# Reordering of the attention prologue across SP, PE, ACT, DVE and Pool, and a move of the FFN bound computation to Pool

A Trainium2 kernel in raw Bass, reviewed for correctness before it was run.

## The reference

~~~python
import numpy as np
import jax
import jax.numpy as jnp
def _softmax(x, axis=-1):
    return jax.nn.softmax(x, axis=axis)
def _gelu(x):
    return jax.nn.gelu(x, approximate=True)
def _silu(x):
    return jax.nn.silu(x)
def _sigmoid(x):
    return jax.nn.sigmoid(x)
def _layernorm(x, axis=-1, eps=1e-05):
    m = jnp.mean(x, axis=axis, keepdims=True)
    v = jnp.var(x, axis=axis, keepdims=True)
    return (x - m) / jnp.sqrt(v + eps)
def _scatter_add(tgt, idx, src, axis=0):
    return tgt.at[idx].add(src)
def _segment_sum(src, seg, n):
    return jax.ops.segment_sum(src, seg, n)
kernel_name = 'mk_seq_postln_d1_jaxref_r4_80ed1f'
def setup_inputs(seed: int=0):
    np.random.seed(seed)
    _w = jnp.asarray
    def _L0_attn_setup():
        import jax, jax.numpy as jnp
        import numpy as np
        N_HEADS = 16
        WINDOW = 128
        EPS = 1e-06
        NEG_INF = -1e+30
        def _l2norm(t):
            n = jnp.sqrt(jnp.sum(t * t, axis=-1, keepdims=True))
            return t / jnp.maximum(n, EPS)
        key = jax.random.key(seed)
        ks = jax.random.split(key, 5)
        B, T, D = (2, 512, 256)
        scale = 1.0 / np.sqrt(D)
        return {'x': jax.random.normal(ks[0], (B, T, D), dtype=jnp.float32), 'Wq': jax.random.normal(ks[1], (D, D), dtype=jnp.float32) * scale, 'Wk': jax.random.normal(ks[2], (D, D), dtype=jnp.float32) * scale, 'Wv': jax.random.normal(ks[3], (D, D), dtype=jnp.float32) * scale, 'Wo': jax.random.normal(ks[4], (D, D), dtype=jnp.float32) * scale}
    _L0_attn_in = _L0_attn_setup()
    def _L0_ffn_setup():
        import jax, jax.numpy as jnp
        import numpy as np
        def _binarize(w):
            alpha = jax.lax.stop_gradient(jnp.mean(jnp.abs(w), axis=1, keepdims=True))
            bw = alpha * jnp.sign(w)
            return w + jax.lax.stop_gradient(bw - w)
        key = jax.random.key(seed)
        k1, k2, k3, k4, k5 = jax.random.split(key, 5)
        D, H = (256, 1024)
        x = jax.random.normal(k1, (64, 196, D), dtype=jnp.float32)
        w1 = jax.random.normal(k2, (H, D), dtype=jnp.float32) * 0.02
        b1 = jax.random.normal(k3, (H,), dtype=jnp.float32) * 0.02
        w2 = jax.random.normal(k4, (D, H), dtype=jnp.float32) * 0.02
        b2 = jax.random.normal(k5, (D,), dtype=jnp.float32) * 0.02
        return {'x': x, 'w1': w1, 'b1': b1, 'w2': w2, 'b2': b2}
    _L0_ffn_in = _L0_ffn_setup()
    _d = {'L0_attn_x': _L0_attn_in['x'], 'L0_attn_Wq': _L0_attn_in['Wq'], 'L0_attn_Wk': _L0_attn_in['Wk'], 'L0_attn_Wv': _L0_attn_in['Wv'], 'L0_attn_Wo': _L0_attn_in['Wo'], 'L0_ffn_w1': _L0_ffn_in['w1'], 'L0_ffn_b1': _L0_ffn_in['b1'], 'L0_ffn_w2': _L0_ffn_in['w2'], 'L0_ffn_b2': _L0_ffn_in['b2']}
    _x0 = _d['L0_attn_x']
    _d['L0_attn_x'] = jax.random.normal(jax.random.fold_in(jax.random.key(seed), 1), (1, 4096, 256), dtype=_x0.dtype)
    del _x0
    return _d
def reference(L0_attn_x, L0_attn_Wq, L0_attn_Wk, L0_attn_Wv, L0_attn_Wo, L0_ffn_w1, L0_ffn_b1, L0_ffn_w2, L0_ffn_b2):
    def _L0_attn_ref(x, Wq, Wk, Wv, Wo):
        import jax, jax.numpy as jnp
        import numpy as np
        N_HEADS = 16
        WINDOW = 128
        EPS = 1e-06
        NEG_INF = -1e+30
        def _l2norm(t):
            n = jnp.sqrt(jnp.sum(t * t, axis=-1, keepdims=True))
            return t / jnp.maximum(n, EPS)
        B, T, D = x.shape
        H, hd = (N_HEADS, D // N_HEADS)
        def proj(W):
            return jnp.einsum('btd,ed->bte', x, W).reshape(B, T, H, hd).transpose(0, 2, 1, 3)
        q = _l2norm(proj(Wq))
        k = _l2norm(proj(Wk))
        v = proj(Wv)
        attn = jnp.einsum('bhqd,bhkd->bhqk', q, k)
        pos = jnp.arange(T)
        rel = pos[None, :] - pos[:, None]
        mask = (rel < 0) | (rel >= WINDOW)
        base = jnp.linspace(0.0, 1.0, H, dtype=x.dtype)
        slopes = jnp.power(jnp.asarray(2.0, x.dtype), -(8.0 * base))
        alibi = -jnp.abs(rel).astype(x.dtype)[None, :, :] * slopes[:, None, None]
        bias = jnp.where(mask[None, :, :], jnp.asarray(NEG_INF, x.dtype), alibi)
        attn = jax.nn.softmax(attn + bias[None], axis=-1)
        out = jnp.einsum('bhqk,bhkd->bhqd', attn, v)
        out = out.transpose(0, 2, 1, 3).reshape(B, T, D)
        return jnp.einsum('btd,ed->bte', out, Wo)
    def _L0_ffn_ref(x, w1, b1, w2, b2):
        import jax, jax.numpy as jnp
        import numpy as np
        def _binarize(w):
            alpha = jax.lax.stop_gradient(jnp.mean(jnp.abs(w), axis=1, keepdims=True))
            bw = alpha * jnp.sign(w)
            return w + jax.lax.stop_gradient(bw - w)
        bw1 = _binarize(w1)
        h = jnp.einsum('bsd,hd->bsh', x, bw1) + b1
        h = jax.nn.gelu(h, approximate=False)
        bw2 = _binarize(w2)
        out = jnp.einsum('bsh,dh->bsd', h, bw2) + b2
        return out
    x = L0_attn_x
    x = _layernorm(x + _L0_attn_ref(x, L0_attn_Wq, L0_attn_Wk, L0_attn_Wv, L0_attn_Wo), axis=-1)
    x = _layernorm(x + _L0_ffn_ref(x, L0_ffn_w1, L0_ffn_b1, L0_ffn_w2, L0_ffn_b2), axis=-1)
    return x
_drawn_inputs = setup_inputs
def setup_inputs(seed=0):
    import zlib
    import numpy as np
    out = dict(_drawn_inputs(seed))
    spreads = {}
    factors = {'L0_ffn_b1': 8.0, 'L0_ffn_b2': 2.923}
    for name, (base, spread) in spreads.items():
        noise = np.random.default_rng([zlib.crc32(name.encode()), seed]).standard_normal(out[name].shape)
        drawn = base * np.exp(spread * noise) if base else spread * noise
        out[name] = jnp.asarray(drawn.astype(out[name].dtype))
    for name, factor in factors.items():
        out[name] = (out[name] * factor).astype(out[name].dtype)
    return out
~~~

## The kernel before

This version passed the check below.

Parts that the change does not touch are left out, as marked.

~~~python
import math
from contextlib import ExitStack
import numpy as np
import concourse.bass as bass
from concourse import mybir
F32 = mybir.dt.float32
F16 = mybir.dt.float16
I32 = mybir.dt.int32
ALU = mybir.AluOpType
ACT = mybir.ActivationFunctionType
AX = mybir.AxisListType
P = 128
D = 256
DC = D // P
T = 4096
NB = T // P
H = 16
HD = D // H
XS = 4
CH = 4
NC = H // CH
HID = 1024
HC = HID // P
GB = 4
NG = NB // GB
LATE = 20
Y_SCALE = 2.0 ** 11
NORM_EPS = 1e-6
LN_EPS = 1e-5
QK_SCALE = 2.0 ** 10
FADE_ZERO = 72
SLOPES = [2.0 ** (-8.0 * h / (H - 1)) for h in range(H)]
NORM_OPS = 6
WARM = 8
WARM_AGAIN = 6
HEAD = 3
EARLY = 5
OWN_AT, NEAR_AT = (2, 3, 4, 5), (0, 1)
def head_of(c, hp, t):
    return CH * c + 2 * t + hp
SLOTS = [head_of(c, hp, t) for c in range(NC) for hp in range(2) for t in range(2)]
WO_SLOTS = [SLOTS[CH * (2 * half + k) + m] for k in range(DC) for m in range(CH) for half in range(2)]
# ... lines 43 to 47 left out
HIDDEN_BANKS = (2, 3, 4, 5, 6, 2, 3, 4, 7, 5, 6, 2, 3, 4, 7, 5)
FIRST_BANKS = (0, 2, 3, 4, 5, 6, 2, 3)
FIRST_BY_ACT = tuple(range(HC))
# ... lines 51 to 67 left out
def build(nc, x, xT, wqkvT, woT, w1, w1T, b1c, w2T, b2, out):
    with ExitStack() as ctx:
        def sb(name, shape, dt=F32):
            return ctx.enter_context(nc.sbuf_tensor(name, shape, dt))
        def sem(name):
            return ctx.enter_context(nc.semaphore(name))
# ... lines 74 to 130 left out
        zstats = sb("zstats", [P, 6])
        last_stats = sb("last_stats", [P, 2, 6])
        zmv = sb("zmv", [P, 2, GB, 2])
        zrstd = sb("zrstd", [P, 2, GB])
        shift = sb("shift", [P, 2 * GB])
        fifth_shift = sb("fifth_shift", [P, 2])
        eps = sb("eps", [P, 1])
        ps = ctx.enter_context(nc.psum_tensor("ps", [P, 8, 512], F32))
        QK, VO, SC, OT = (0, 2), 1, 3, 7
        first_values = (ps[:, VO, 0:D],) + tuple(ps[:, OT, D * half:D * half + D] for half in (0, 1, 0, 1))
        rden_in_psum = ps[:, VO, D + 192:D + 192 + H]
        late_rden = ps[:, VO, 0:H]
        parts_in_psum = tuple(ps[:, VO, D + 64 * n:D + 64 * n + 2 * H + 1] for n in range(3))
        def in_psum(i, next3):
            return next3 and (not isinstance(i, int) or i > -HEAD)
        def root_parts(i, next3):
            return parts_in_psum if in_psum(i, next3) else (half[:], nt_a[:], nt_b[:])
        ZBANKS, LAST_ZBANKS = (0, 1, 0, 1), (0, 1, 2, 3)
        LAST_HALVES = 3, 4
# ... lines 150 to 166 left out
        s_done, exp_done, cut_ready = sem("s_done"), sem("exp_done"), sem("cut_ready")
        pv_done, sums_turned = sem("pv_done"), sem("sums_turned")
        rden_done, onorm_done = sem("rden_done"), sem("onorm_done")
        ot_ready, wo_done = sem("ot_ready"), sem("wo_done")
        resid_done, stats_done, aggr_done, ln_seed = (
            sem(n) for n in ("resid_done", "stats_done", "aggr_done", "ln_seed"))
        prep, w2_summed = sem("prep"), sem("w2_summed")
        sgn_ready, bias_ready, means_done = sem("sgn_ready"), sem("bias_ready"), sem("means_done")
        own_cut = sem("own_cut")
        abs_done = sem("abs_done")
        bound_done, bound_turned, bound_max_done, bound_all = (
            sem(n) for n in ("bound_done", "bound_turned", "bound_max_done", "bound_all"))
        y_done, yhi_done, ylo_done, yb_done = (sem(n) for n in ("y_done", "yhi_done", "ylo_done", "yb_done"))
        y_in = [sem("y_in_even"), sem("y_in_odd")]
        late_rooted = sem("late_rooted")
        padded, late_padded = sem("padded"), sem("late_padded")
        h_done, gelu_done, hhi_done, hlo_done = (sem(n) for n in ("h_done", "gelu_done", "hhi_done", "hlo_done"))
        ffn2_done = sem("ffn2_done")
        zscaled, zsum, zstat, zaggr = (sem(n) for n in ("zscaled", "zsum", "zstat", "zaggr"))
# ... lines 186 to 191 left out
        def _(sp):
            def load_block(n, slot):
                count(sp, v_done, n - XS + 1)
                sp.dma_start(xt[:, slot], xT[n]).then_inc(x_in[slot], 16)
                sp.dma_start(resid[:, n, :], x[n]).then_inc(x_in[slot], 16)
            def turn_parts(n, s):
                scored, doubled = (n - 2) * NC, n + 1
                if not isinstance(n, int):
# ... lines 200 to 202 left out
                if isinstance(n, int) and (n < HEAD or n == NB - 1):
                    sp.wait_ge(first_low, n + 1 if n < HEAD else HEAD + 1)
                sp.wait_ge(parts_ready, doubled)
                sp.dma_start_transpose(qkT[:, :, s, :],
                                       parts[:, s % 2].rearrange("p h a d -> p (h a d)")).then_inc(qk_in[s % 2], 16)
            sp.dma_start(wqkv[:, 0, 0:2 * D], wqkvT[:, 0, 0:2 * D]).then_inc(wqk_in[0], 16)
            for n in range(1, XS):
                sp.dma_start(xt[:, n], xT[n]).then_inc(x_in[n], 16)
            sp.dma_start(wqkv[:, :, 2 * D:3 * D], wqkvT[:, :, 2 * D:3 * D]).then_inc(wv_in, 16)
            sp.dma_start(w2_t, w2T).then_inc(w2_in, 16)
            for n in range(HEAD):
                load_block(XS + n, n)
                turn_parts(n, n)
            sp.dma_start(wo[:], woT).then_inc(wo_in, 16)
            turn_parts(3, 3)
            load_block(XS + 3, 3)
            for n in range(2):
                sp.dma_start(resid[:, n, :], x[n]).then_inc(first_resid[0], 16)
            turn_parts(XS, 0)
            for n in range(2, XS):
                sp.dma_start(resid[:, n, :], x[n]).then_inc(first_resid[1], 16)
            load_block(2 * XS, 0)
            for s in range(1, XS):
                turn_parts(XS + s, s)
                load_block(2 * XS + s, s)
            with sp.Fori(0, NB // XS - 5) as t:
                for s in range(XS):
                    turn_parts(t * XS + 2 * XS + s, s)
# ... lines 231 to 279 left out
        def _(pe):
            def scores(i, c, par, slot, both):
                turned, taken = 8 * (i - par) + 16, i * NC + c - 1
                if not isinstance(i, int):
# ... lines 284 to 350 left out
            def project_out(q, par):
                pe.wait_ge(ot_ready, q + 1)
                pe.wait_ge(sums_turned, q + 2)
                for k in range(DC):
                    mm = nc.tensor.matmul(ps[:, OT, D * par:D * par + D], oT[:, par, k, :], wo[:, k, :],
                                          start=(k == 0), stop=(k == DC - 1))
                mm.then_inc(wo_done, 1)
            def project_late(q):
                pe.wait_ge(ot_ready, q + 1)
                pe.wait_ge(v_ready, NB)
                count(pe, resid_done, q if q > NB - 4 else 0)
                for k in range(DC):
# ... lines 363 to 413 left out
            first_value(2)
            for c in range(2):
                scores(1, c, 1, 1, True)
            project_qk(5, 1)
            for c in range(2, NC):
                scores(1, c, 1, 1, True)
            project_qk(6, 2)
            scores(2, 0, 0, 2, True)
            first_value(3)
            for c in range(1, NC):
                scores(2, c, 0, 2, True)
            pe.wait_ge(v_ready, 4)
            for c in range(NC):
                weighted_sum(0, c, 0)
            scores(3, 0, 1, 3, True)
            pe.wait_ge(sums_turned, 1)
            first_value(4)
            for c in range(1, NC):
                scores(3, c, 1, 3, True)
            pe.wait_ge(v_ready, 5)
            for c in range(NC):
                weighted_sum(1, c, 1)
            pe.wait_ge(wo_in, 16)
            with pe.Fori(0, (NB - 12) // XS) as t:
                for n in range(XS):
                    step(t * XS + 4 + n, n)
            def turn_bound():
                pe.wait_ge(bound_done, 1)
                pe.wait_ge(v_ready, NB)
                pe.wait_ge(onorm_done, NB - 3)
                nc.tensor.transpose(turned_at, bound1[:], id32[:]).then_inc(bound_turned, 1)
            def spread_bound():
                pe.wait_ge(bound_max_done, 1)
                nc.tensor.matmul(bound_at, mean_ones[0:1, :], bound_max[:], start=True, stop=True).then_inc(bound_all, 1)
            def hidden(n, k, par):
                bank = hidden_bank(n, k, par)
                if isinstance(n, int) and n == 0:
# ... lines 451 to 453 left out
                    elif k < 6:
                        pe.wait_ge(exp_done, NB * NC - (k < 4))
                    else:
                        pe.wait_ge(hlo_done, FIRST_BANKS.index(bank) + 1)
                elif isinstance(n, int) and n == 1:
# ... lines 459 to 461 left out
                    else:
                        pe.wait_ge(sums_turned, NB)
                else:
                    pe.wait_ge(hlo_done, n * HC + k - bank_age(par * HC + k) + 1)
                if k == 0:
                    pe.wait_ge(y_in[par], (n - par) * 8 + 16)
                for m, (a, c) in enumerate((a, c) for a in range(2) for c in range(DC)):
                    mm = nc.tensor.matmul(ps[:, bank, :], sgn1[:, c, P * k:P * k + P], yT[:, par, a, c, :, :],
                                          start=(m == 0), stop=(m == 2 * DC - 1))
                mm.then_inc(h_done, 1)
            def means():
                pe.wait_ge(w2_summed, 4)
                pe.wait_ge(abs_done, 8)
                nc.tensor.matmul(mean_at, mean_ones[:], w2_sum[:], start=True, stop=True).then_inc(means_done, 1)
            def second(g, b, par, banks=ZBANKS):
                if b < 2 or banks is ZBANKS:
                    count(pe, zscaled, g * GB + b - 1)
                if isinstance(g, int) and g == 0:
                    if b == 0:
                        pe.wait_ge(sgn_ready, 2 * GB)
                        pe.wait_ge(hlo_done, 1)
                    elif b == 1:
# ... lines 484 to 560 left out
        def _(act):
# ... lines 562 to 580 left out
            def double(n, par):
# ... lines 582 to 585 left out
                nc.scalar.activation(parts[:, par, 0:H, 2:4, :], parts[:, par, 0:H, 0:2, :],
                                     ACT.Copy).then_inc(parts_ready, 1)
            def exps(i, c, slot, both=True):
                own, near = OWN_AT[slot], NEAR_AT[slot % 2]
                at = slice(near, own + 1, own - near)
                act.wait_ge(s_done, i * NC + c + 1)
                if c == 0:
                    count(act, pv_done, i - 2)
# ... lines 594 to 600 left out
                nc.scalar.activation(to, scored, ACT.Exp, scale=QK_SCALE ** -2).then_inc(exp_done, 1)
            def step(i, slot, next2=True, next3=True, ln=True, doubled=True, before_rows=None, amid=None, tail=None):
                par = slot % 2
                exps(i, 0, slot)
# ... lines 605 to 621 left out
            def norm_of(i, next3, ln):
                base, cols = norm_base(i, next3), norm_columns(next3, ln)
                if not next3:
                    act.wait_ge(ln_seed, i - 3)
                root(root_parts(i, next3)[0][:, cols], lnx[:, cols], rnorm[:, cols], newton, base, 1)
            def signs2(quarter):
                rows = slice(quarter * HC // GB, quarter * HC // GB + HC // GB)
                act.wait_ge(w2_in, 16)
                nc.scalar.activation(sgn2[:, rows, :], w2_t[:, rows, :], ACT.Sign).then_inc(sgn_ready, 1)
            def signs1(quarter):
                cols = slice(quarter * HID // GB, quarter * HID // GB + HID // GB)
                act.wait_ge(w1t_in, 16 * XS)
                nc.scalar.activation(sgn1[:, :, cols], w1_t[:, :, cols], ACT.Sign).then_inc(sgn_ready, 1)
            act.dma_start(xt[:, 0], xT[0]).then_inc(x_in[0], 16)
            act.dma_start(wqkv[:, 1, 0:2 * D], wqkvT[:, 1, 0:2 * D]).then_inc(wqk_in[1], 16)
            nc.scalar.preload_act_table_set("natural_log_exp_and_others")
            act.wait_ge(layout, 4)
            nc.scalar.activation(fade_parts[:], fade_parts[:], ACT.Exp, scale=-1.0).then_inc(fade_made, 1)
            squares(0, 0)
# ... lines 641 to 647 left out
            norm_of(-1, True, False)
            squares(3, 1)
            signs2(1)
            high_halves(2, 0, first=True)
            norm_of(0, True, False)
            for i in range(3):
                for c in (0, 1):
                    exps(i, c, i, i > 0)
                squares(i + 4, i % 2)
                high_halves(i + 3, 1 - i % 2)
                for c in (2, 3):
                    exps(i, c, i, i > 0)
                norm_of(i + 1, True, False)
            for c in range(NC):
                exps(3, c, 3)
            with act.Fori(0, (NB - LATE) // XS) as t:
                for n in range(XS):
                    step(t * XS + 4 + n, n)
            for n in range(XS):
                step(NB - LATE + 4 + n, n, ln=False)
            def high_y(n, b, par):
                act.wait_ge(y_done, n * GB + b + 1)
                count(act, y_in[par], (n - par) * 8)
                nc.scalar.activation(yparts[:, par, 0, :, b, :], resid4[:, n * GB + b, :, :], ACT.Copy).then_inc(yhi_done, 1)
            def gelu_of(n, k, par):
                act.wait_ge(h_done, n * HC + k + 1)
                bank = ps[:, hidden_bank(n, k, par), :]
                nc.scalar.activation(bank, bank, ACT.Gelu, bias=bias1[:, k:k + 1],
                                     scale=alpha1[:, k:k + 1]).then_inc(gelu_done, 1)
            def high_hidden(n, k, par):
                act.wait_ge(gelu_done, n * HC + k + 1)
                nc.scalar.activation(hid[par][:, 0, k, :], ps[:, hidden_bank(n, k, par), :], ACT.Copy,
                                     scale=h_scale[:]).then_inc(hhi_done, 1)
            def activate(n, par, nxt=True):
                if not isinstance(n, int) or n > 1:
                    act.wait_ge(ffn2_done, n * GB - GB)
                for b in range(GB):
                    pair = (2 * b, 2 * b + 1)
# ... lines 686 to 706 left out
            step(NB - 10, 2, ln=False, tail=lambda: high_y(0, 2, 0))
            step(NB - 9, 3, ln=False, tail=lambda: high_y(0, 3, 0))
            for n in range(4):
                step(NB - 8 + n, n, ln=False)
            step(NB - 4, 0, ln=False, amid=lambda: signs1(0))
            step(NB - 3, 1, next3=False, ln=False, doubled=False, amid=lambda: signs1(1), tail=lambda: high_y(1, 0, 1))
            step(NB - 2, 2, next2=False, next3=False, ln=False, amid=middle_signs, tail=lambda: high_y(1, 1, 1))
            step(NB - 1, 3, next2=False, next3=False, ln=False, amid=last_signs, tail=high_pair)
            nc.scalar.preload_act_table_set("gelu_and_others")
            act.wait_ge(abs_done, 7)
            gelu_of(0, 0, 0)
            gelu_of(0, 1, 0)
            act.wait_ge(abs_done, 10)
            high_hidden(0, 0, 0)
            high_hidden(0, 1, 0)
            for k in range(2, HC):
                gelu_of(0, k, 0)
                high_hidden(0, k, 0)
            activate(1, 1)
            with act.Fori(0, (NG - 4) // 2) as t:
                for par in range(2):
                    activate(t * 2 + 2 + par, par)
            activate(NG - 2, 0)
            activate(NG - 1, 1, nxt=False)
            def end_rows(n, rows, shifts, scales):
                act.wait_ge(end_root, n + 1)
                for b, m in enumerate(rows):
                    nc.scalar.activation(resid[:, m, :], resid[:, m, :], ACT.Identity, bias=shifts[:, b:b + 1],
# ... lines 735 to 740 left out
        def _(dve):
            def rsqrt_seed(s, half_, eps, op, done, scale=1.0):
                nc.vector.tensor_scalar(half_, s, eps, -0.5 / scale ** 2, op, ALU.mult).then_inc(done, 1)
            def rsqrt_round(half_, a, b, y, done, base):
                dve.wait_ge(done, base + 3)
                nc.vector.tensor_tensor(a, half_, y, ALU.mult).then_inc(done, 1)
                dve.wait_ge(done, base + 4)
                nc.vector.tensor_tensor(b, a, y, ALU.mult).then_inc(done, 1)
                dve.wait_ge(done, base + 5)
                nc.vector.scalar_tensor_tensor(out=y, in0=b, scalar=1.5, in1=y, op0=ALU.add,
                                               op1=ALU.mult).then_inc(done, 1)
            def turn_sums(q):
                dve.wait_ge(pv_done, q + 1)
                count(dve, onorm_done, q)
                nc.vector.transpose(turned[:].rearrange("p b d -> p (b d)"), ps[:, OT, :]).then_inc(sums_turned, 1)
            def scale_sums(q, par):
                to = late_rden if isinstance(q, int) and q >= NB - 3 else rden_in_psum
                dve.wait_ge(sums_turned, q + 1)
                nc.vector.reciprocal(to, turned[:, :, HD]).then_inc(rden_done, 1)
                dve.wait_ge(rden_done, q + 1)
                count(dve, ot_ready, q)
                nc.vector.tensor_tensor(otok[:].rearrange("p b a d -> p a b d"),
                                        turned[:, :, 0:HD].rearrange("p (a b) d -> p a b d", a=2),
                                        to.rearrange("p (a b) -> p a b", a=2).unsqueeze(3).to_broadcast(
                                            [P, 2, H // 2, HD]),
                                        ALU.mult).then_inc(onorm_done, 1)
                dve.wait_ge(onorm_done, q + 1)
                count(dve, wo_done, q - 1)
# ... lines 769 to 773 left out
            def add_output(q, par=0, late=False):
# ... lines 775 to 777 left out
                added = ps[:, VO, D:2 * D] if late else ps[:, OT, D * par:D * par + D]
                nc.vector.tensor_tensor(resid[:, q, :], resid[:, q, :], added, ALU.add).then_inc(resid_done, 1)
            def row_stats(n, to):
                dve.wait_ge(consts, 2)
# ... lines 782 to 859 left out
            made.then_inc(layout, 1)
            nc.vector.memset(ps[:, OT, :], 0.0).then_inc(consts, 1)
            nc.vector.memset(ps[:, SC:SC + 4, :], 0.0)
            dve.wait_ge(idx_made, 1)
# ... lines 864 to 870 left out
            for n in range(2):
                nc.vector.tensor_scalar(fade_parts[:, n, :, :], slope_of[:], positions[:, n:n + 1], None,
                                        ALU.mult).then_inc(layout, 1)
            dve.wait_ge(fade_made, 1)
            nc.vector.tensor_tensor(fade[:], fade_parts[:, :, 0, :], fade_parts[:, :, 1, :], ALU.mult).then_inc(fade_made, 1)
            dve.wait_ge(fade_made, 2)
            for at in range(2):
# ... lines 878 to 884 left out
            def abs_w1(quarter):
                rows = slice(quarter * HC // XS, quarter * HC // XS + HC // XS)
                dve.wait_ge(w1_in[quarter], 16)
                nc.vector.tensor_reduce(alpha1[:, rows], w1_nat[:, rows, :], AX.X, ALU.add,
                                        apply_absolute_value=True).then_inc(abs_done, 1)
            def take_bound():
                dve.wait_ge(bound_turned, 1)
# ... lines 892 to 896 left out
            sums_of(1)
            dve.wait_ge(v_done, 1)
            seeds_of(1, False)
            split_keys(0)
# ... lines 901 to 906 left out
            round_of(-1, True, False)
            normalise_rows(2, 0)
            dve.wait_ge(first_low, 2)
            sums_of(3)
            seeds_of(3, False)
            split_keys(2)
            round_of(0, True, False)
            normalise_rows(3, 1)
            dve.wait_ge(first_low, 3)
            fade_values(0, 0)
            sums_of(4)
            seeds_of(4, False)
            fade_values(1, 1)
            round_of(1, True, False)
            normalise_rows(4, 0)
            double(3, 1)
            fade_values(2, 2)
            sums_of(5)
            seeds_of(5, False)
            abs_w2(0, P // 2)
            fade_values(3, 3)
            round_of(2, True, False)
            normalise_rows(5, 1)
            double(4, 0)
            sums_of(6)
            seeds_of(6, False)
            abs_w2(P // 2, P)
            turn_sums(0)
            dve.wait_ge(newton, norm_base(3, True) + 3)
            scale_sums(0, 0)
            round_of(3, True, False)
            normalise_rows(6, 0)
            fade_values(4, 0)
            double(5, 1)
            abs_w2(P, P + P // 2)
            abs_w2(P + P // 2, D)
            step(4, 0, prev_ln=False, prev3=False)
            dve.wait_ge(first_resid[1], 16 * 2)
            with dve.Fori(0, 2) as t:
                for n in range(XS):
                    step(t * XS + 5 + n, (n + 1) % XS)
            for n in range(XS - 1):
                step(NB - LATE + 1 + n, (n + 1) % XS)
            step(NB - LATE + 4, 0, ln=False, late=True)
            for n in range(2 * XS):
                step(NB - LATE + 5 + n, (n + 1) % XS, prev_ln=False, ln=False, late=True)
            def size_of_bias():
                dve.wait_ge(bias_in, 16 * 2)
                nc.vector.scalar_tensor_tensor(out=abs_bias[:], in0=bias1[:], scalar=-1.0, in1=bias1[:], op0=ALU.mult,
                                               op1=ALU.max).then_inc(abs_done, 1)
            def bound_rows():
                dve.wait_ge(abs_done, 5)
                nc.vector.tensor_tensor(bound[:], abs_bias[:], alpha1[:], ALU.add).then_inc(abs_done, 1)
                dve.wait_ge(abs_done, 6)
                nc.vector.tensor_reduce(bound1[:], bound[:], AX.X, ALU.max).then_inc(bound_done, 1)
                nc.vector.tensor_scalar(alpha1[:], alpha1[:], 1.0 / (D * Y_SCALE), None, ALU.mult).then_inc(abs_done, 1)
            def scale_bound():
                dve.wait_ge(bound_all, 1)
                nc.vector.tensor_scalar(bound1[:], bound_at, 1e-30 / HID, HID * 2.0 ** -14, ALU.max, ALU.mult).then_inc(abs_done, 1)
            def hidden_scales():
                dve.wait_ge(abs_done, 8)
                nc.vector.reciprocal(h_scale[:], bound1[:]).then_inc(abs_done, 1)
                dve.wait_ge(abs_done, 9)
                nc.vector.tensor_scalar(h_scale[:].bitcast(I32), h_scale[:].bitcast(I32), 0x7F800000, None,
                                        ALU.bitwise_and).then_inc(abs_done, 1)
                dve.wait_ge(abs_done, 10)
                nc.vector.tensor_scalar(h_unscale[:].bitcast(I32), h_scale[:].bitcast(I32), -1.0, float(254 << 23),
                                        ALU.mult, ALU.add).then_inc(abs_done, 1)
            def second_scale():
                dve.wait_ge(means_done, 1)
                dve.wait_ge(abs_done, 11)
                nc.vector.tensor_scalar(alpha2[:], mean_at, h_unscale[:], Y_SCALE, ALU.mult, ALU.mult).then_inc(prep, 1)
            def late_stats(n):
                row_stats(n, mv_late[:, n - NB + LATE, :])
            for n in range(4):
                step(NB - 7 + n, (n + 1) % XS, prev_ln=False, ln=False, late=True)
                abs_w1(n)
            size_of_bias()
            bound_rows()
            turn_sums(NB - 6)
            dve.wait_ge(newton, norm_base(NB - 4, True) + 3)
            scale_sums(NB - 6, 0)
            round_of(NB - 4, True, False)
            normalise_rows(NB - 1, 1)
            add_output(NB - 7, 1)
            late_stats(NB - 7)
            fade_values(NB - 2, 2)
            split_keys(NB - 1)
            turn_sums(NB - 5)
            scale_sums(NB - 5, 1)
            add_output(NB - 6, 0)
            fade_values(NB - 1, 3)
            late_stats(NB - 6)
            turn_sums(NB - 4)
            scale_sums(NB - 4, 0)
            take_bound()
            add_output(NB - 5, 1)
            scale_bound()
            hidden_scales()
            second_scale()
# ... lines 1007 to 1013 left out
            def scale_out(g, b, banks=ZBANKS):
                m = g * GB + b
                dve.wait_ge(ffn2_done, m + 1)
                if not isinstance(g, int) or g > 0:
                    dve.wait_ge(zsum, m - GB + 1)
                nc.vector.tensor_tensor(z[:, b, :], ps[:, banks[b], 0:D], alpha2[:], ALU.mult).then_inc(zscaled, 1)
            def statistics(g, b, par, stat=None):
                m = g * GB + b
                counted = m + 1 if stat is None else stat
# ... lines 1023 to 1031 left out
            def normalise(g, b, par):
# ... lines 1033 to 1036 left out
                nc.vector.tensor_scalar(resid[:, m, :], resid[:, m, :], zmv[:, par, b, 0:1], zrstd[:, par, b:b + 1],
                                        ALU.subtract, ALU.mult).then_inc(z_ready, 1)
            def late_row(m):
                dve.wait_ge(consts, 2)
                dve.wait_ge(late_rooted, m // GB - (NB - LATE) // GB + 1)
                nc.vector.tensor_scalar(resid[:, m, :], resid[:, m, :], mv_late[:, m - NB + LATE, 0:1],
                                        late_rstd[:, m - NB + LATE:m - NB + LATE + 1],
                                        ALU.subtract, ALU.mult).then_inc(y_done, 1)
            def finish_first():
                for b in range(GB):
# ... lines 1047 to 1052 left out
            def finish_group(g, par):
                for b in range(GB):
# ... lines 1055 to 1062 left out
                    elif b == 1:
                        if isinstance(g, int) and g == NG - 2:
                            dve.wait_ge(zrooted, NG - 2)
                            nc.vector.scalar_tensor_tensor(out=fifth_shift[:], in0=zmv[:, 1, 2:4, 0], scalar=-1.0,
                                                           in1=zrstd[:, 1, 2:4], op0=ALU.mult,
                                                           op1=ALU.mult).then_inc(end_root, 1)
                    elif b == 2 or not isinstance(g, int) or g < NG - 2:
                        normalise(g - 1, 2 * b - 4, 1 - par)
# ... lines 1071 to 1144 left out
        def _(pool):
            nc.gpsimd.iota(idx_i[:], pattern=[[0, 1]], base=0, channel_multiplier=1).then_inc(idx_made, 1)
            nc.gpsimd.memset(power[:], -0.5)
            nc.gpsimd.memset(pad[:], LN_EPS * Y_SCALE ** 2)
            nc.gpsimd.memset(id16[:], 0.0).then_inc(id_zero, 1)
            nc.gpsimd.memset(id32[:], 0.0).then_inc(id_zero, 1)
            pool.wait_ge(id_zero, 2)
            for m in (id16, id32):
                nc.gpsimd.affine_select(out=m[:], in_=m[:], compare_op=ALU.not_equal, fill=1.0, base=0,
                                        pattern=[[-1, P]], channel_multiplier=1).then_inc(id_made, 1)
            def cut_tile(i, pair, slot, near):
                chunks = pool.to_reg(i * NC + 2 * pair + 2)
                pool.wait_ge(id_zero, 2)
                pool.wait_ge(exp_done, chunks)
                at = prob[:, NEAR_AT[slot % 2] if near else OWN_AT[slot], 2 * CH * pair:2 * CH * pair + 2 * CH, :]
                return nc.gpsimd.affine_select(out=at, in_=at, compare_op=ALU.is_ge, fill=0.0, base=-near,
# ... lines 1161 to 1168 left out
            def low_halves(n, par):
                split = pool.to_reg(n + 1)
                pool.wait_ge(id_zero, 2)
                pool.wait_ge(hi_done, split)
                src = qkn[:, par, :].rearrange("p (h d) -> p h d", d=HD)
                queries = nc.gpsimd.tensor_tensor(parts[:, par, 0:H, 1, :], src[:, 0:H, :], parts[:, par, 0:H, 0, :],
# ... lines 1175 to 1178 left out
                nc.gpsimd.tensor_tensor(parts[:, par, H:2 * H, 2:4, :],
                                        src[:, H:2 * H, :].unsqueeze(2).to_broadcast([P, H, 2, HD]),
                                        parts[:, par, H:2 * H, 0:2, :], ALU.subtract).then_inc(lo_done, 1)
            def step(i, slot, next2=True, both=True, low_at=1, ahead=0, behind=None):
                for pair in range(NC // 2):
                    if next2 and pair == low_at:
# ... lines 1185 to 1187 left out
                    low_halves(i + 2 + ahead, (slot + ahead) % 2)
                if behind:
                    behind()
            for n in range(HEAD):
                pool.wait_ge(first_high, n + 1)
                nc.gpsimd.tensor_tensor(parts[:, n % 2, 0:H, 1, :], qkn[:, n % 2, 0:D].rearrange("p (h d) -> p h d", d=HD),
                                        parts[:, n % 2, 0:H, 0, :], ALU.subtract).then_inc(lo_done, 1)
            step(0, 0, both=False, ahead=1)
            step(1, 1, ahead=1)
            step(2, 2, low_at=2, ahead=1)
            step(3, 3, next2=False)
            step(4, 0, low_at=0)
            with pool.Fori(0, (NB - 16) // XS) as t:
                for n in range(XS):
                    step(t * XS + 5 + n, (n + 1) % XS, low_at=0)
            def low_y(n, b, par):
                m = n * GB + b
                blocks = m + 1
                pool.wait_ge(id_zero, 2)
                pool.wait_ge(yhi_done, blocks)
                nc.gpsimd.tensor_tensor(yparts[:, par, 1, :, b, :], resid4[:, m, :, :], yparts[:, par, 0, :, b, :],
                                        ALU.subtract).then_inc(ylo_done, 1)
            def add_b2(n, b):
                m = n * GB + b
                blocks = m + 1
                pool.wait_ge(id_zero, 2)
                pool.wait_ge(ylo_done, blocks)
                nc.gpsimd.tensor_tensor(resid[:, m, :], resid[:, m, :], bias2[:], ALU.add).then_inc(yb_done, 1)
            def add_residual(g, b):
                m = g * GB + b
                blocks = m + 1
                pool.wait_ge(id_zero, 2)
                pool.wait_ge(yb_done, blocks)
                pool.wait_ge(zscaled, blocks)
                nc.gpsimd.tensor_tensor(resid[:, m, :], z[:, b, :], resid[:, m, :], ALU.add).then_inc(zsum, 1)
            def root(g, par):
                summed = g * GB + GB
                pool.wait_ge(id_zero, 2)
                pool.wait_ge(zaggr, summed)
                nc.gpsimd.tensor_tensor(zvar[:, 0:GB], zmv[:, par, :, 1], pad[:, 0:GB], ALU.add).then_inc(padded, 1)
                pool.wait_ge(id_zero, 2)
                pool.wait_ge(padded, g + 1)
                nc.gpsimd.tensor_tensor(zrstd[:, par, :], zvar[:, 0:GB], power[:, 0:GB], ALU.pow).then_inc(zrooted, 1)
            def late_root(g):
                cols = slice(g * GB - NB + LATE, g * GB - NB + LATE + GB)
                pool.wait_ge(aggr_done, g * GB + GB)
                nc.gpsimd.tensor_scalar(zvar[:, cols], mv_late[:, cols, 1], LN_EPS, Y_SCALE ** -2, ALU.add,
                                        ALU.mult).then_inc(late_padded, 1)
                pool.wait_ge(late_padded, g - (NB - LATE) // GB + 1)
                nc.gpsimd.tensor_tensor(late_rstd[:, cols], zvar[:, cols], power[:, 0:GB], ALU.pow).then_inc(late_rooted, 1)
            def end_root_of(n, summed, var, cols):
                blocks = cols.stop - cols.start
                pool.wait_ge(zaggr, summed)
                nc.gpsimd.tensor_tensor(zvar[:, 0:blocks], var, pad[:, 0:blocks], ALU.add).then_inc(padded, 1)
                pool.wait_ge(padded, NG - 1 + n)
                nc.gpsimd.tensor_tensor(rnorm[:, cols], zvar[:, 0:blocks], power[:, 0:blocks], ALU.pow).then_inc(end_rooted, 1)
            def group_step(g, par, nxt2=True):
                if nxt2:
# ... lines 1246 to 1251 left out
                            root(g - 1, 1 - par)
                    if nxt2:
                        add_b2(g + 2, b)
            step(NB - 11, 1, low_at=0, behind=lambda: low_y(0, 0, 0))
            step(NB - 10, 2, low_at=0, behind=lambda: low_y(0, 1, 0))
            step(NB - 9, 3, low_at=0, behind=lambda: low_y(0, 2, 0))
            step(NB - 8, 0, low_at=0, behind=lambda: low_y(0, 3, 0))
            for n in range(1, 4):
                step(NB - 8 + n, n, low_at=0)
            step(NB - 4, 0, low_at=0)
            step(NB - 3, 1, low_at=0)
            step(NB - 2, 2, next2=False)
            for pair in range(NC // 2):
                cut_tile(NB - 1, pair, 3, 1).then_inc(cut_ready, 1)
                cut_tile(NB - 1, pair, 3, 0).then_inc(own_cut, 1)
            for b in range(GB):
                low_y(1, b, 1)
            pool.wait_ge(bias_in, 16 * 2)
            nc.gpsimd.tensor_scalar(bias2[:], bias2[:], Y_SCALE, 1.0, ALU.mult, ALU.mult).then_inc(bias_ready, 1)
            pool.wait_ge(bias_ready, 1)
            for n in range(2):
                for b in range(GB):
# ... lines 1274 to 1290 left out
_OUT = "out_dram"
def kernel(L0_attn_x, L0_attn_Wq, L0_attn_Wk, L0_attn_Wv, L0_attn_Wo, L0_ffn_w1, L0_ffn_b1, L0_ffn_w2, L0_ffn_b2):
# ... lines 1293 to 1312 left out
    args = [nc.dram_tensor(f"in_{n}", a.shape, F32, kind="ExternalInput").ap() for n, a in arrays.items()]
    out = nc.dram_tensor(_OUT, (T, D), F32, kind="ExternalOutput").ap()
# ... lines 1315 to 1318 left out
~~~

## The change

The change shortens the start of the pipeline. The fifth block's value projection goes to the VO bank instead of OT, so PE can issue it earlier and run the first weighted sums without waiting on v_ready 4 and 5. The SP loads, the ACT high halves and the DVE value fades are reordered to match. Near the end of attention, the bias-plus-alpha sum and the scaling of `alpha1` move from DVE to Pool under two new semaphores, and the `abs_done` counts are renumbered.

~~~diff
--- before.py
+++ after.py
@@ -136,9 +136,9 @@
         fifth_shift = sb("fifth_shift", [P, 2])
         eps = sb("eps", [P, 1])
         ps = ctx.enter_context(nc.psum_tensor("ps", [P, 8, 512], F32))
         QK, VO, SC, OT = (0, 2), 1, 3, 7
-        first_values = (ps[:, VO, 0:D],) + tuple(ps[:, OT, D * half:D * half + D] for half in (0, 1, 0, 1))
+        first_values = (ps[:, VO, 0:D],) + tuple(ps[:, OT, D * half:D * half + D] for half in (0, 1, 0)) + (ps[:, VO, 0:D],)
         rden_in_psum = ps[:, VO, D + 192:D + 192 + H]
         late_rden = ps[:, VO, 0:H]
         parts_in_psum = tuple(ps[:, VO, D + 64 * n:D + 64 * n + 2 * H + 1] for n in range(3))
         def in_psum(i, next3):
@@ -172,9 +172,9 @@
             sem(n) for n in ("resid_done", "stats_done", "aggr_done", "ln_seed"))
         prep, w2_summed = sem("prep"), sem("w2_summed")
         sgn_ready, bias_ready, means_done = sem("sgn_ready"), sem("bias_ready"), sem("means_done")
         own_cut = sem("own_cut")
-        abs_done = sem("abs_done")
+        abs_done, bound_summed, alpha_scaled = sem("abs_done"), sem("bound_summed"), sem("alpha_scaled")
         bound_done, bound_turned, bound_max_done, bound_all = (
             sem(n) for n in ("bound_done", "bound_turned", "bound_max_done", "bound_all"))
         y_done, yhi_done, ylo_done, yb_done = (sem(n) for n in ("y_done", "yhi_done", "ylo_done", "yb_done"))
         y_in = [sem("y_in_even"), sem("y_in_odd")]
@@ -209,17 +209,18 @@
             for n in range(1, XS):
                 sp.dma_start(xt[:, n], xT[n]).then_inc(x_in[n], 16)
             sp.dma_start(wqkv[:, :, 2 * D:3 * D], wqkvT[:, :, 2 * D:3 * D]).then_inc(wv_in, 16)
             sp.dma_start(w2_t, w2T).then_inc(w2_in, 16)
-            for n in range(HEAD):
+            for n in range(2):
                 load_block(XS + n, n)
                 turn_parts(n, n)
+            for n in range(2, XS):
+                turn_parts(n, n)
+                load_block(XS + n, n)
+            turn_parts(XS, 0)
             sp.dma_start(wo[:], woT).then_inc(wo_in, 16)
-            turn_parts(3, 3)
-            load_block(XS + 3, 3)
             for n in range(2):
                 sp.dma_start(resid[:, n, :], x[n]).then_inc(first_resid[0], 16)
-            turn_parts(XS, 0)
             for n in range(2, XS):
                 sp.dma_start(resid[:, n, :], x[n]).then_inc(first_resid[1], 16)
             load_block(2 * XS, 0)
             for s in range(1, XS):
@@ -419,21 +420,21 @@
                 scores(1, c, 1, 1, True)
             project_qk(6, 2)
             scores(2, 0, 0, 2, True)
             first_value(3)
-            for c in range(1, NC):
+            scores(2, 1, 0, 2, True)
+            pe.wait_ge(newton, norm_base(2, True) + NORM_OPS)
+            first_value(4)
+            for c in range(2, NC):
                 scores(2, c, 0, 2, True)
-            pe.wait_ge(v_ready, 4)
             for c in range(NC):
                 weighted_sum(0, c, 0)
-            scores(3, 0, 1, 3, True)
-            pe.wait_ge(sums_turned, 1)
-            first_value(4)
-            for c in range(1, NC):
+            for c in range(2):
                 scores(3, c, 1, 3, True)
-            pe.wait_ge(v_ready, 5)
             for c in range(NC):
                 weighted_sum(1, c, 1)
+            for c in range(2, NC):
+                scores(3, c, 1, 3, True)
             pe.wait_ge(wo_in, 16)
             with pe.Fori(0, (NB - 12) // XS) as t:
                 for n in range(XS):
                     step(t * XS + 4 + n, n)
@@ -470,9 +471,9 @@
                                           start=(m == 0), stop=(m == 2 * DC - 1))
                 mm.then_inc(h_done, 1)
             def means():
                 pe.wait_ge(w2_summed, 4)
-                pe.wait_ge(abs_done, 8)
+                pe.wait_ge(abs_done, 6)
                 nc.tensor.matmul(mean_at, mean_ones[:], w2_sum[:], start=True, stop=True).then_inc(means_done, 1)
             def second(g, b, par, banks=ZBANKS):
                 if b < 2 or banks is ZBANKS:
                     count(pe, zscaled, g * GB + b - 1)
@@ -653,11 +654,11 @@
             for i in range(3):
                 for c in (0, 1):
                     exps(i, c, i, i > 0)
                 squares(i + 4, i % 2)
+                exps(i, 2, i, i > 0)
                 high_halves(i + 3, 1 - i % 2)
-                for c in (2, 3):
-                    exps(i, c, i, i > 0)
+                exps(i, 3, i, i > 0)
                 norm_of(i + 1, True, False)
             for c in range(NC):
                 exps(3, c, 3)
             with act.Fori(0, (NB - LATE) // XS) as t:
@@ -712,12 +713,12 @@
             step(NB - 3, 1, next3=False, ln=False, doubled=False, amid=lambda: signs1(1), tail=lambda: high_y(1, 0, 1))
             step(NB - 2, 2, next2=False, next3=False, ln=False, amid=middle_signs, tail=lambda: high_y(1, 1, 1))
             step(NB - 1, 3, next2=False, next3=False, ln=False, amid=last_signs, tail=high_pair)
             nc.scalar.preload_act_table_set("gelu_and_others")
-            act.wait_ge(abs_done, 7)
+            act.wait_ge(alpha_scaled, 1)
             gelu_of(0, 0, 0)
             gelu_of(0, 1, 0)
-            act.wait_ge(abs_done, 10)
+            act.wait_ge(abs_done, 8)
             high_hidden(0, 0, 0)
             high_hidden(0, 1, 0)
             for k in range(2, HC):
                 gelu_of(0, k, 0)
@@ -912,32 +913,32 @@
             split_keys(2)
             round_of(0, True, False)
             normalise_rows(3, 1)
             dve.wait_ge(first_low, 3)
-            fade_values(0, 0)
             sums_of(4)
             seeds_of(4, False)
-            fade_values(1, 1)
+            for n in range(HEAD):
+                fade_values(n, n)
             round_of(1, True, False)
             normalise_rows(4, 0)
             double(3, 1)
-            fade_values(2, 2)
             sums_of(5)
             seeds_of(5, False)
             abs_w2(0, P // 2)
             fade_values(3, 3)
             round_of(2, True, False)
             normalise_rows(5, 1)
             double(4, 0)
             sums_of(6)
+            dve.wait_ge(v_done, 5)
             seeds_of(6, False)
             abs_w2(P // 2, P)
             turn_sums(0)
+            fade_values(4, 0)
             dve.wait_ge(newton, norm_base(3, True) + 3)
             scale_sums(0, 0)
             round_of(3, True, False)
             normalise_rows(6, 0)
-            fade_values(4, 0)
             double(5, 1)
             abs_w2(P, P + P // 2)
             abs_w2(P + P // 2, D)
             step(4, 0, prev_ln=False, prev3=False)
@@ -953,37 +954,33 @@
             def size_of_bias():
                 dve.wait_ge(bias_in, 16 * 2)
                 nc.vector.scalar_tensor_tensor(out=abs_bias[:], in0=bias1[:], scalar=-1.0, in1=bias1[:], op0=ALU.mult,
                                                op1=ALU.max).then_inc(abs_done, 1)
-            def bound_rows():
-                dve.wait_ge(abs_done, 5)
-                nc.vector.tensor_tensor(bound[:], abs_bias[:], alpha1[:], ALU.add).then_inc(abs_done, 1)
-                dve.wait_ge(abs_done, 6)
+            def largest_row():
+                dve.wait_ge(bound_summed, 1)
                 nc.vector.tensor_reduce(bound1[:], bound[:], AX.X, ALU.max).then_inc(bound_done, 1)
-                nc.vector.tensor_scalar(alpha1[:], alpha1[:], 1.0 / (D * Y_SCALE), None, ALU.mult).then_inc(abs_done, 1)
             def scale_bound():
                 dve.wait_ge(bound_all, 1)
                 nc.vector.tensor_scalar(bound1[:], bound_at, 1e-30 / HID, HID * 2.0 ** -14, ALU.max, ALU.mult).then_inc(abs_done, 1)
             def hidden_scales():
-                dve.wait_ge(abs_done, 8)
+                dve.wait_ge(abs_done, 6)
                 nc.vector.reciprocal(h_scale[:], bound1[:]).then_inc(abs_done, 1)
-                dve.wait_ge(abs_done, 9)
+                dve.wait_ge(abs_done, 7)
                 nc.vector.tensor_scalar(h_scale[:].bitcast(I32), h_scale[:].bitcast(I32), 0x7F800000, None,
                                         ALU.bitwise_and).then_inc(abs_done, 1)
-                dve.wait_ge(abs_done, 10)
+                dve.wait_ge(abs_done, 8)
                 nc.vector.tensor_scalar(h_unscale[:].bitcast(I32), h_scale[:].bitcast(I32), -1.0, float(254 << 23),
                                         ALU.mult, ALU.add).then_inc(abs_done, 1)
             def second_scale():
                 dve.wait_ge(means_done, 1)
-                dve.wait_ge(abs_done, 11)
+                dve.wait_ge(abs_done, 9)
                 nc.vector.tensor_scalar(alpha2[:], mean_at, h_unscale[:], Y_SCALE, ALU.mult, ALU.mult).then_inc(prep, 1)
             def late_stats(n):
                 row_stats(n, mv_late[:, n - NB + LATE, :])
             for n in range(4):
                 step(NB - 7 + n, (n + 1) % XS, prev_ln=False, ln=False, late=True)
                 abs_w1(n)
             size_of_bias()
-            bound_rows()
             turn_sums(NB - 6)
             dve.wait_ge(newton, norm_base(NB - 4, True) + 3)
             scale_sums(NB - 6, 0)
             round_of(NB - 4, True, False)
@@ -993,8 +990,9 @@
             fade_values(NB - 2, 2)
             split_keys(NB - 1)
             turn_sums(NB - 5)
             scale_sums(NB - 5, 1)
+            largest_row()
             add_output(NB - 6, 0)
             fade_values(NB - 1, 3)
             late_stats(NB - 6)
             turn_sums(NB - 4)
@@ -1193,14 +1191,19 @@
                 nc.gpsimd.tensor_tensor(parts[:, n % 2, 0:H, 1, :], qkn[:, n % 2, 0:D].rearrange("p (h d) -> p h d", d=HD),
                                         parts[:, n % 2, 0:H, 0, :], ALU.subtract).then_inc(lo_done, 1)
             step(0, 0, both=False, ahead=1)
             step(1, 1, ahead=1)
-            step(2, 2, low_at=2, ahead=1)
+            step(2, 2, ahead=1)
             step(3, 3, next2=False)
             step(4, 0, low_at=0)
             with pool.Fori(0, (NB - 16) // XS) as t:
                 for n in range(XS):
                     step(t * XS + 5 + n, (n + 1) % XS, low_at=0)
+            def bound_rows():
+                pool.wait_ge(abs_done, 5)
+                nc.gpsimd.tensor_tensor(bound[:], abs_bias[:], alpha1[:], ALU.add).then_inc(bound_summed, 1)
+                nc.gpsimd.tensor_scalar(alpha1[:], alpha1[:], 1.0 / (D * Y_SCALE), 1.0, ALU.mult,
+                                        ALU.mult).then_inc(alpha_scaled, 1)
             def low_y(n, b, par):
                 m = n * GB + b
                 blocks = m + 1
                 pool.wait_ge(id_zero, 2)
@@ -1257,9 +1260,9 @@
             step(NB - 9, 3, low_at=0, behind=lambda: low_y(0, 2, 0))
             step(NB - 8, 0, low_at=0, behind=lambda: low_y(0, 3, 0))
             for n in range(1, 4):
                 step(NB - 8 + n, n, low_at=0)
-            step(NB - 4, 0, low_at=0)
+            step(NB - 4, 0, low_at=0, behind=bound_rows)
             step(NB - 3, 1, low_at=0)
             step(NB - 2, 2, next2=False)
             for pair in range(NC // 2):
                 cut_tile(NB - 1, pair, 3, 1).then_inc(cut_ready, 1)
~~~

## The check

The check is the build for the chip, then a run in the instruction-level simulator with its race detector on. The run must end, and the outputs must be finite and agree with the reference within bounds. The ways it can end:

A. it passes
B. a data race: two accesses to the same memory (SBUF, PSUM or DRAM) that nothing orders, a PSUM bank conflict among them
C. a semaphore race: a wait that different increments can meet, or an increment or clear that is not ordered with a wait and can change what the wait sees
D. deadlock or hang: instructions wait on each other for ever, whether the build finds the cycle, the simulator stops, or the run times out
E. NaN or inf turns up in an output or on the way
F. wrong values: finite, but they differ from the reference by more than the check allows
G. a read of memory that was never written or still holds another tile's data, or an access out of bounds
H. the build refuses the kernel: no space, an operand or instruction that the hardware rules do not allow, or a check of the builder such as low-precision accumulation
I. the chip stops the program with an error

## The review, before the run

**VO bank, PE write of `first_value(4)`.** PE waits for `norm_base(2, True) + NORM_OPS`, the last DVE op of `round_of(2)`. DVE completes in order, so fades 0 to 3 are finished by then. That frees VO columns 0:D (fade 0) and OT (fade 3), and it replaces the old `v_ready, 4` wait. The next DVE use of the VO scratch is `seeds_of(6)`, now behind `dve.wait_ge(v_done, 5)`. The PE write is fenced on both sides.

**VO bank, ACT against DVE (least trusted).** `parts_in_psum` lies in VO columns D and up. After each seed but the first, ACT's `root(root_parts(i, next3)[0]...)` reads it.
- In the visible old code DVE leaves VO alone between a seed and newton base+3. `fade_values(0, 0)` stood before `seeds_of(4, False)`, and `scale_sums(0, 0)` stands behind `dve.wait_ge(newton, norm_base(3, True) + 3)`.
- `fade_values(0, 0)`, which reads `ps[:, VO, 0:D]`, now follows `seeds_of(4, False)`. ACT's `norm_of(1)` may be reading the same bank, and no visible line orders the two.
- `fade_values(4, 0)` now also reads VO. It sits after `seeds_of(6, False)` but before the newton base(3)+3 wait, so `norm_of(3)` may overlap it.
- The columns are disjoint, but the Trainium skill's page "PSUM — Partial Sum Buffer" counts two engines on one bank and quadrant as a collision, reads against reads included. Whether the detector does so too is the open question.

**OT bank.** `pe.wait_ge(sums_turned, 1)` is gone. `weighted_sum(1)` overwrites OT, which `turn_sums(0)` reads. `project_out` cannot supply the order, because the first one comes after `weighted_sum(1)`. `scores(3, 1)` waits on exponentials, not on `turn_sums(0)`. Safety rests on a wait inside `weighted_sum`, which is not shown.

**Value slot 0.** `fade_values(4, 0)` overwrites block 0's values. It follows `turn_sums(0)`, which waits for pv_done 1, so `weighted_sum(0)` has finished. Safe.

**`alpha1` on Pool.** `tensor_tensor` reads `alpha1`, and the next `tensor_scalar` writes it in place with no wait on `bound_summed`. Elsewhere the kernel does wait for this same-engine hazard: `add_b2` waits `ylo_done` before rewriting `resid`, which `low_y` read. In-order lanes make it benign on the same partitions, but a strict detector could report it.

**`abs_done` counts.** Four `abs_w1` and the bias give 5, `scale_bound` 6, reciprocal 7, mask 8, unscale 9. The visible waits 5, 6, 6, 7, 8, 8 and 9 all match. `gelu_of` waits `alpha_scaled`, which follows `abs_done` 5 and so covers `bias1`. `largest_row` waits `bound_summed`.

**Deadlock.**
- newton base(2)+6 needs fade 3 (`first_value(3)`, already issued), `squares(5)`, `high_halves(4)` and `exps(1, 3)`. None needs later PE work.
- `turn_sums(0)` needs `scores(2, 2..3)` and `weighted_sum(0)`. These need `exps(2, 0..1)` and the cuts of blocks 0 and 1, all reachable.
- `step(2, 2, ahead=1)` runs `low_halves(5)` before the second pair. It needs `high_halves(5)`, after `exps(2, 2)`, which is available.
- Pool's `bound_rows` waits for DVE's `size_of_bias`. The DVE work before it needs Pool only through `step(NB - 4)`, which comes first.
- SP: load 6 now follows turn 2, and turn 2 does not need block 6. `wo` follows turn 4, while PE needs `wo` only before its loop.

**Numerics and shapes.** The Pool scaling multiplies by the same constant and then by 1.0. `bound` uses the unscaled `alpha1`, as before. No new buffer is read before it is written.

The pass case needs read/read sharing of VO to be tolerated, a hidden `sums_turned` wait, and the Pool overwrite to be accepted.

A 37%, B 51%, C 2%, D 5%, E 0.5%, F 2%, G 1%, H 1%, I 0.5%.

Forecast: B.

## The result

The version failed with a data race.

~~~text
PsumBankConflict: PSUM bank conflict (core 0): Activation READ(ps) and the earlier DVE READ(ps) both use PSUM bank 1, partitions 0-31, and nothing orders them: the earlier instruction is DVE instruction #77 and engine Activation is only synchronized with DVE instructions through #76. Two engines may not access one 2048-byte PSUM bank within the same 32-partition quadrant at the same time, reads included and whether or not their bytes overlap (here partitions 0-127 on DVE and 0-127 on Activation): the bank is one single-ported RAM per partition and the hardware does not arbitrate. On trn2 the NEFF runs to completion and NRT reports TRAINIUM_NC_ERROR_TYPE_PSUM_COLLISION (NRT_EXEC_COMPLETED_WITH_ERR, code 1004), a colliding read can return corrupted data and a colliding Activation or DVE write is mostly dropped; measured for every pairing of a PE write, an Activation read or write and a DVE read or write in one block, clean across quadrants and across banks. Order the two with a semaphore wait, or put them on different banks. (neuron-cc's scheduler fences such pairs, in a pass concourse does not run; Tile serializes the accesses to each PSUM bank.)
Prior Instruction I-4010 : DVE TensorTensor wait:S[v_done]>=3 out=[dt.float32@faded_set:[[2176, 128], [1088, 2], [17, 16], [1, 16]]] in=[dt.float32@ps_set+512:[[4096, 128], [0, 2], [1, 256]], dt.float32@fade_set:[[32, 128], [1, 32], [0, 16]]] op=AluOpType.mult  update:S[v_ready]++1
Current Instruction I-2910 : ACT Activation wait:S[newton]>=25 out=[dt.float32@lnx_set:[[33, 128], [1, 32]]] in=[dt.float32@ps_set+768:[[4096, 128], [1, 32]], 0, -2, 0] func=ActivationFunctionType.Ln  update:S[newton]++1
~~~

## The repair

A later version passed the same check. Against the failing version:

~~~diff
--- before.py
+++ after.py
@@ -652,18 +652,20 @@
             high_halves(2, 0, first=True)
             norm_of(0, True, False)
             for i in range(3):
                 for c in (0, 1):
                     exps(i, c, i, i > 0)
                 squares(i + 4, i % 2)
                 exps(i, 2, i, i > 0)
                 high_halves(i + 3, 1 - i % 2)
                 exps(i, 3, i, i > 0)
+                if i == 0:
+                    act.wait_ge(v_ready, 1)
                 norm_of(i + 1, True, False)
             for c in range(NC):
                 exps(3, c, 3)
             with act.Fori(0, (NB - LATE) // XS) as t:
                 for n in range(XS):
                     step(t * XS + 4 + n, n)
             for n in range(XS):
                 step(NB - LATE + 4 + n, n, ln=False)
             def high_y(n, b, par):
@@ -927,20 +929,20 @@
             fade_values(3, 3)
             round_of(2, True, False)
             normalise_rows(5, 1)
             double(4, 0)
             sums_of(6)
             dve.wait_ge(v_done, 5)
             seeds_of(6, False)
             abs_w2(P // 2, P)
             turn_sums(0)
+            dve.wait_ge(newton, norm_base(3, True) + 3)
             fade_values(4, 0)
-            dve.wait_ge(newton, norm_base(3, True) + 3)
             scale_sums(0, 0)
             round_of(3, True, False)
             normalise_rows(6, 0)
             double(5, 1)
             abs_w2(P, P + P // 2)
             abs_w2(P + P // 2, D)
             step(4, 0, prev_ln=False, prev3=False)
             dve.wait_ge(first_resid[1], 16 * 2)
             with dve.Fori(0, 2) as t:
~~~

## Which parts matter

Each of these was run through the same check:

- only the part of the repair at lines 661 to 661 (from `norm_of(i + 1, True, False)`) of the failing version: failed with a data race ("PsumBankConflict: PSUM bank conflict (core 0): DVE READ(ps) and the earlier Activation READ(ps) both use PSUM bank 1, partitions 0-31, and nothing orders them: the earlier instruction is Activation instruction #49 and engine DVE is only synchronized with Activation instructions through #44. Two engines may not access one 2048-byte PSUM bank within the same 32-partition quadrant at the same time, reads included and whether or not their bytes overlap (here partitions 0-127 on Activation and 0-127 on DVE): the bank is one single-ported RAM per partition and")
- only the part of the repair at lines 936 to 937 (from `fade_values(4, 0)`) of the failing version: failed with a data race, as before

## Why

**The two instructions.** The printed Activation instruction is an `Ln` that reads `ps_set+768` and waits `S[newton]>=25`. Word 768 is bank 1 (VO), column D, which is `parts_in_psum[0]`. The DVE instruction is a multiply that reads `ps_set+512`, columns 0:D of the same bank, against `fade`. It writes slot 0 of `faded` and increments `v_ready`.

**Which block each belongs to.** A norm adds `NORM_OPS = 6` to `newton`: one seed, two Activation steps and the three DVE instructions of `rsqrt_round`. `norm_base` is left out, but if the norms for blocks 0 to 3 come first, the norm for block 4 has base 24. Its `Ln` then waits for 25, so it belongs to `norm_of(1)`, the first trip of ACT's loop.

Both `fade_values(0, 0)` and `fade_values(4, 0)` read VO 0:D into slot 0. The later one comes after `round_of(1, True, False)`, which waits for base + 3, and so after this `Ln`. The conflicting fade is therefore `fade_values(0, 0)`. Its printed wait `v_done>=3` cannot be traced, because the body of `fade_values` is left out.

**How the order was lost.** Before the change DVE ran `fade_values(0, 0)`, then `sums_of(4)`, then `seeds_of(4, False)`. The seed raised `newton` to 25, so ACT's wait on 25 also covered the fade, since DVE is in order. After the change the seed comes first and the fade follows:

- DVE through #76, which is consistent with the end of `seeds_of(4, False)`: `newton` reaches 25.
- DVE #77: the fade reads bank 1.
- ACT: 25 is met, and `Ln` reads bank 1.

The tool says the same: Activation is synchronized with DVE only through #76. The columns are disjoint, but the bank is shared.

**The second conflict.** `first_values[4]` moved from OT to `ps[:, VO, 0:D]`. `fade_values(4, 0)` moved to a place after `seeds_of(6, False)` but before `dve.wait_ge(newton, norm_base(3, True) + 3)`. It can overlap `norm_of(3)`, which reads its parts from VO. In the old order this fade came after `round_of(3)` and read OT.

**The repair.** Both parts are needed, and the runs of parts show it.

- `if i == 0: act.wait_ge(v_ready, 1)` makes `norm_of(1)` wait for the first fade. Run alone, it removes the first message and exposes the second: a DVE read against the earlier Activation instruction #49, with DVE synchronized only through #44. That text is cut before the instructions are printed, so naming them `fade_values(4, 0)` and the `Ln` of `norm_of(3)` is an inference, supported by the other half of the repair.
- Moving the `newton` wait ahead of `fade_values(4, 0)` makes DVE wait until ACT has finished its steps for that norm. Run alone, it leaves the failure as before.

Both are real semaphore orders, so they cure the fault and do not merely silence the check. Putting `fade_values(0, 0)` back before `seeds_of(4, False)` should serve in place of the first part (not run).

**What is unrelated.** The repaired version keeps the changed SP order, the dropped `sums_turned` wait on PE, the Pool `bound_rows`, the renumbered `abs_done` waits and the new low-half order, and it passes. None of them is at fault under this check.

## On a chip

Yes, if the two reads meet in time: the Trainium skill's page "PSUM — Partial Sum Buffer" reports that a ScalarE read and a VectorE read of one bank and quadrant raise `PSUM_COLLISION` (status 1004) even at disjoint columns, and that colliding readers mostly get wrong data. A bad `Ln` input would spoil a row norm, and a bad fade input would spoil the values. Whether the reads do overlap depends on timing that no run here shows.

## The review in hindsight

The review was right, and named both conflicts. The deciding step was "`fade_values(0, 0)`, which reads `ps[:, VO, 0:D]`, now follows `seeds_of(4, False)`", paired with ACT's `norm_of(1)`. It set the old order against the new one and found no visible line that orders the two. It also placed `fade_values(4, 0)` before the base(3)+3 wait, which is, by the inference above, the second conflict that the run of one part laid bare.

One step could have gone further. "Whether the detector does so too is the open question" helped to hold the pass case at 37%. The code gives a hint: the old order kept every visible DVE read of VO outside the span from a seed to the wait for base + 3.

Its two other data-race suspicions, the missing `sums_turned` wait and Pool's in-place overwrite of `alpha1`, were closed by the repaired version, which keeps both and passes.

## What to carry to other kernels

When an instruction moves from before a semaphore increment to after it, every waiter on that increment loses the order that the increment gave it against that instruction, so list those waiters and the banks they touch. Track PSUM by bank and quadrant, not by column, and count a read by one engine against a read by another as a conflict unless something orders them. When a buffer moves into a bank that another engine reads, check its readers as well as its writers, and look for a second conflict after the first is fixed: here each half of the repair alone still failed.
